# Dependency declarations for the indirect scatters into the sorted-token buffer and the expert-output buffer in DRAM

A Trainium2 kernel in Tile, reviewed for correctness before it was run.

## The reference

~~~python
import numpy as np
import jax
import jax.numpy as jnp
def _softmax(x, axis=-1):
    return jax.nn.softmax(x, axis=axis)
def _gelu(x):
    return jax.nn.gelu(x, approximate=True)
def _silu(x):
    return jax.nn.silu(x)
def _sigmoid(x):
    return jax.nn.sigmoid(x)
def _layernorm(x, axis=-1, eps=1e-05):
    m = jnp.mean(x, axis=axis, keepdims=True)
    v = jnp.var(x, axis=axis, keepdims=True)
    return (x - m) / jnp.sqrt(v + eps)
def _scatter_add(tgt, idx, src, axis=0):
    return tgt.at[idx].add(src)
def _segment_sum(src, seg, n):
    return jax.ops.segment_sum(src, seg, n)
kernel_name = 'mk_sandwich_d1_jaxref_r4_72d827'
def setup_inputs(seed: int=0):
    np.random.seed(seed)
    _w = jnp.asarray
    def _L0_attn_setup():
        import jax, jax.numpy as jnp
        import numpy as np
        D_MODEL = 256
        NUM_HEADS = 16
        D_H = D_MODEL // NUM_HEADS
        BATCH, SEQ = (4, 512)
        key = jax.random.key(seed)
        kx, kq, kk, kv, ko = jax.random.split(key, 5)
        sigma = (2.0 / (D_MODEL + D_MODEL)) ** 0.5
        def trunc(k):
            return jax.random.truncated_normal(k, -3.0, 3.0, (D_MODEL, D_MODEL), dtype=jnp.float32) * sigma
        return {'x': jax.random.normal(kx, (BATCH, SEQ, D_MODEL), dtype=jnp.float32), 'Wq': trunc(kq), 'Wk': trunc(kk), 'Wv': trunc(kv), 'Wo': trunc(ko)}
    _L0_attn_in = _L0_attn_setup()
    def _L0_ffn_setup():
        import jax, jax.numpy as jnp
        import numpy as np
        ALPHA = 1.702
        LIMIT = 7.0
        TOP_K = 2
        key = jax.random.key(seed)
        ks = jax.random.split(key, 4)
        B, S, H, E, I = (2, 256, 256, 8, 512)
        return {'hidden_states': jax.random.normal(ks[0], (B, S, H), jnp.float32), 'router_weight': jax.random.normal(ks[1], (E, H), jnp.float32), 'router_bias': jnp.zeros((E,), jnp.float32), 'gate_up_proj': jax.random.normal(ks[2], (E, H, 2 * I), jnp.float32) * 0.02, 'gate_up_bias': jnp.zeros((E, 2 * I), jnp.float32), 'down_proj': jax.random.normal(ks[3], (E, I, H), jnp.float32) * 0.02, 'down_bias': jnp.zeros((E, H), jnp.float32)}
    _L0_ffn_in = _L0_ffn_setup()
    _d = {'L0_attn_x': _L0_attn_in['x'], 'L0_attn_Wq': _L0_attn_in['Wq'], 'L0_attn_Wk': _L0_attn_in['Wk'], 'L0_attn_Wv': _L0_attn_in['Wv'], 'L0_attn_Wo': _L0_attn_in['Wo'], 'L0_ffn_router_weight': _L0_ffn_in['router_weight'], 'L0_ffn_router_bias': _L0_ffn_in['router_bias'], 'L0_ffn_gate_up_proj': _L0_ffn_in['gate_up_proj'], 'L0_ffn_gate_up_bias': _L0_ffn_in['gate_up_bias'], 'L0_ffn_down_proj': _L0_ffn_in['down_proj'], 'L0_ffn_down_bias': _L0_ffn_in['down_bias']}
    _x0 = _d['L0_attn_x']
    _d['L0_attn_x'] = jax.random.normal(jax.random.fold_in(jax.random.key(seed), 1), (8, 1024, 256), dtype=_x0.dtype)
    del _x0
    return _d
def reference(L0_attn_x, L0_attn_Wq, L0_attn_Wk, L0_attn_Wv, L0_attn_Wo, L0_ffn_router_weight, L0_ffn_router_bias, L0_ffn_gate_up_proj, L0_ffn_gate_up_bias, L0_ffn_down_proj, L0_ffn_down_bias):
    def _L0_attn_ref(x, Wq, Wk, Wv, Wo):
        import jax, jax.numpy as jnp
        import numpy as np
        D_MODEL = 256
        NUM_HEADS = 16
        D_H = D_MODEL // NUM_HEADS
        BATCH, SEQ = (4, 512)
        B, S, D = x.shape
        H, Dh = (NUM_HEADS, D_H)
        q = jnp.einsum('oi,bsi->bso', Wq, x)
        k = jnp.einsum('oi,bsi->bso', Wk, x)
        v = jnp.einsum('oi,bsi->bso', Wv, x)
        q = q.reshape(B, S, H, Dh).transpose(0, 2, 1, 3)
        k = k.reshape(B, S, H, Dh).transpose(0, 2, 1, 3)
        v = v.reshape(B, S, H, Dh).transpose(0, 2, 1, 3)
        scale = 1.0 / jnp.sqrt(jnp.asarray(Dh, dtype=x.dtype))
        score = jnp.einsum('bhnd,bhmd->bhnm', q, k) * scale
        causal = jnp.tril(jnp.ones((S, S), dtype=bool))
        score = jnp.where(causal, score, -jnp.inf)
        attn = jax.nn.softmax(score, axis=-1)
        out = jnp.einsum('bhnm,bhmd->bhnd', attn, v)
        out = out.transpose(0, 2, 1, 3).reshape(B, S, D)
        return jnp.einsum('oi,bsi->bso', Wo, out)
    def _L0_ffn_ref(hidden_states, router_weight, router_bias, gate_up_proj, gate_up_bias, down_proj, down_bias):
        import jax, jax.numpy as jnp
        import numpy as np
        ALPHA = 1.702
        LIMIT = 7.0
        TOP_K = 2
        B, S, H = hidden_states.shape
        E, _, two_I = gate_up_proj.shape
        I = two_I // 2
        flat = hidden_states.reshape(B * S, H)
        logits = flat @ router_weight.T + router_bias
        scores = jax.nn.softmax(logits, axis=-1)
        topk_w, topk_idx = jax.lax.top_k(scores, TOP_K)
        gu = jnp.einsum('th,ehn->ten', flat, gate_up_proj) + gate_up_bias
        gate = jnp.minimum(gu[..., :I], LIMIT)
        up = jnp.clip(gu[..., I:], -LIMIT, LIMIT)
        glu = gate * jax.nn.sigmoid(gate * ALPHA)
        act = (up + 1.0) * glu
        down = jnp.einsum('tei,eih->teh', act, down_proj) + down_bias
        gathered = jnp.take_along_axis(down, topk_idx[:, :, None], axis=1)
        out = (gathered * topk_w[:, :, None]).sum(axis=1)
        return out.reshape(B, S, H)
    x = L0_attn_x
    x = x + _layernorm(_L0_attn_ref(_layernorm(x, axis=-1), L0_attn_Wq, L0_attn_Wk, L0_attn_Wv, L0_attn_Wo), axis=-1)
    x = x + _layernorm(_L0_ffn_ref(_layernorm(x, axis=-1), L0_ffn_router_weight, L0_ffn_router_bias, L0_ffn_gate_up_proj, L0_ffn_gate_up_bias, L0_ffn_down_proj, L0_ffn_down_bias), axis=-1)
    return x
_drawn_inputs = setup_inputs
def setup_inputs(seed=0):
    import zlib
    import numpy as np
    out = dict(_drawn_inputs(seed))
    spreads = {'L0_ffn_router_bias': (0.0, 0.486),
     'L0_ffn_gate_up_bias': (0.0, 0.1),
     'L0_ffn_down_bias': (0.0, 0.1)}
    factors = {}
    for name, (base, spread) in spreads.items():
        noise = np.random.default_rng([zlib.crc32(name.encode()), seed]).standard_normal(out[name].shape)
        drawn = base * np.exp(spread * noise) if base else spread * noise
        out[name] = jnp.asarray(drawn.astype(out[name].dtype))
    for name, factor in factors.items():
        out[name] = (out[name] * factor).astype(out[name].dtype)
    return out
~~~

## The kernel before

This version passed the check below.

~~~python
import itertools
from collections import deque
from contextlib import ExitStack
import concourse.bass as bass
import concourse.tile as tile
from concourse import mybir
from concourse.bass import ds, ts
from concourse.masks import make_identity
from concourse._compat import with_exitstack
F32 = mybir.dt.float32
AF = mybir.ActivationFunctionType
ALU = mybir.AluOpType
AX = mybir.AxisListType
PSUM = bass.MemoryType.PSUM
P = 128
EPS = 1e-5
NEG = -3.0e38
ALPHA = 1.702
LIMIT = 7.0
def lockstep(*gens):
    live = list(gens)
    while live:
        for g in list(live):
            if next(g, "end") == "end":
                live.remove(g)
@with_exitstack
def attn_moe_kernel(
    ctx: ExitStack,
    tc: tile.TileContext,
    x: bass.AP,
    wq: bass.AP,
    wk: bass.AP,
    wv: bass.AP,
    wo: bass.AP,
    router_w: bass.AP,
    router_b: bass.AP,
    gate_up: bass.AP,
    gate_up_b: bass.AP,
    down: bass.AP,
    down_b: bass.AP,
    out: bass.AP,
):
    nc = tc.nc
    B, S, D = x.shape
    H = 16
    DH = D // H
    HS = 32
    HG = P // HS
    NG = H // HG
    VS = DH + 1
    KT = D // P
    NB = S // P
    QC = 512
    NC = S // QC
    E = router_w.shape[0]
    FF = down.shape[1]
    FT = FF // P
    TB = 512
    NT = B * S // TB
    NTB = TB // P
    I32 = mybir.dt.int32
    TOPK = 2
    TS = 256
    TN = TS // P
    R = B * S + TS
    ROWS = E * R + TS
    NTILES = (B * S * TOPK - E) // TS + E
    const = ctx.enter_context(tc.tile_pool(name="const", bufs=1))
    small = ctx.enter_context(tc.tile_pool(name="small", bufs=4))
    dram = ctx.enter_context(tc.tile_pool(name="dram", bufs=1, space=bass.MemoryType.DRAM))
    x1_dram = [
        dram.tile([P, NTB, D], F32, tag=f"x1d{t}", name=f"x1d{t}") for t in range(NT)
    ]
    xs_dram = dram.tile([ROWS, D + 1], F32, name="xsd")
    yt_dram = dram.tile([B * S * TOPK + TS, D], F32, name="ytd")
    bias_dram = dram.tile([E, P, 2 * FT + D], F32, name="biasd")
    x_t = x.rearrange("b (t n p) d -> (b t) p n d", p=P, n=NTB)
    out_t = out.rearrange("b (t n p) d -> (b t) p n d", p=P, n=NTB)
    ident = const.tile([P, P], F32, name="ident")
    make_identity(nc, ident)
    nhalf = const.tile([P, NTB], F32, name="nhalf")
    nc.gpsimd.memset(nhalf, -0.5)
    cmask = const.tile([P, QC], F32, name="cmask")
    nc.gpsimd.memset(cmask, 0.0)
    nc.gpsimd.affine_select(
        out=cmask[:, QC - P :], in_=cmask[:, QC - P :], compare_op=ALU.is_ge, fill=NEG,
        base=0, pattern=[[-1, P]], channel_multiplier=1,
    )
    lower = const.tile([P, NTB, E, E], F32, name="lower")
    nc.gpsimd.memset(lower, 1.0)
    nc.gpsimd.affine_select(
        out=lower, in_=lower, compare_op=ALU.is_gt, fill=0.0,
        base=0, pattern=[[0, NTB], [1, E], [-1, E]], channel_multiplier=0,
    )
    upper = const.tile([P, NTB, E, E], F32, name="upper")
    nc.gpsimd.memset(upper, 1.0)
    nc.gpsimd.affine_select(
        out=upper, in_=upper, compare_op=ALU.is_gt, fill=0.0,
        base=0, pattern=[[0, NTB], [-1, E], [1, E]], channel_multiplier=0,
    )
    before = const.tile([P, P], F32, name="before")
    nc.gpsimd.memset(before, 1.0)
    nc.gpsimd.affine_select(
        out=before, in_=before, compare_op=ALU.is_gt, fill=0.0,
        base=0, pattern=[[1, P]], channel_multiplier=-1,
    )
    ones = const.tile([P, P], F32, name="ones")
    nc.gpsimd.memset(ones, 1.0)
    region = const.tile([P, NTB, E], F32, name="region")
    nc.gpsimd.iota(
        region, pattern=[[0, NTB], [R, E]], base=0, channel_multiplier=0,
        allow_small_or_imprecise_dtypes=True,
    )
    zeros = const.tile([P, TN, D + 1], F32, name="zeros")
    nc.gpsimd.memset(zeros, 0.0)
    nc.gpsimd.iota(
        zeros[:, :, D], pattern=[[P, TN]], base=B * S * TOPK, channel_multiplier=1,
        allow_small_or_imprecise_dtypes=True,
    )
    place = const.tile([P, NTB], F32, name="place")
    nc.gpsimd.iota(
        place, pattern=[[TOPK, NTB]], base=0, channel_multiplier=TOPK * NTB,
        allow_small_or_imprecise_dtypes=True,
    )
    wT = {
        name: const.tile([P, KT, D], F32, name=f"w{name}T") for name in ("q", "k", "v", "o")
    }
    rwT = const.tile([P, KT, E], F32, name="rwT")
    rbias = const.tile([P, NTB, E], F32, name="rbias")
    slots = const.tile([P, NT, TOPK, NTB], I32, name="slots")
    chosen_w = const.tile([P, NT, TOPK, NTB], F32, name="chosen_w")
    count = const.tile([P, E], F32, name="count")
    nc.gpsimd.memset(count, 0.0)
    attn = ExitStack()
    xp = attn.enter_context(tc.tile_pool(name="xload", bufs=2))
    def load_x(b):
        xt = xp.tile([P, NB, D], F32, tag="x", name=f"x_{b}")
        for t in range(NB // NTB):
            nc.sync.dma_start(out=xt[:, ts(t, NTB), :], in_=x_t[b * (NB // NTB) + t])
        return xt
    xs = {0: load_x(0)}
    with tc.tile_pool(name="wprep", bufs=2) as wp, tc.tile_pool(
        name="wprep_ps", bufs=2, space=PSUM
    ) as wps:
        for name, w in (("q", wq), ("k", wk), ("v", wv), ("o", wo)):
            wr = wp.tile([P, KT, D], F32, tag="wr")
            nc.sync.dma_start(out=wr, in_=w.rearrange("(t p) i -> p t i", p=P))
            for kt in range(KT):
                ps = wps.tile([P, KT, P], F32, tag="wps")
                for ot in range(KT):
                    nc.tensor.transpose(ps[:, ot, :], wr[:, ot, ts(kt, P)], ident)
                psf = ps.rearrange("p t o -> p (t o)")
                if name == "q":
                    nc.scalar.activation(wT[name][:, kt, :], psf, AF.Copy, scale=DH**-0.5)
                else:
                    nc.vector.tensor_copy(wT[name][:, kt, :], psf)
        rwr = wp.tile([E, D], F32, tag="rwr")
        nc.sync.dma_start(out=rwr, in_=router_w)
        ps = wps.tile([P, KT, E], F32, tag="wps")
        for kt in range(KT):
            nc.tensor.transpose(ps[:, kt, :], rwr[:, ts(kt, P)], ident[:E, :E])
        nc.vector.tensor_copy(rwT, ps)
        gubr = wp.tile([E * 2 * FT, P], F32, tag="gubr")
        nc.sync.dma_start(out=gubr, in_=gate_up_b.rearrange("e (c p) -> (e c) p", p=P))
        ps = wps.tile([P, E * 2 * FT], F32, tag="wps")
        nc.tensor.transpose(ps, gubr, ident[: E * 2 * FT, : E * 2 * FT])
        bias = wp.tile([P, E, 2 * FT + D], F32, tag="bias")
        nc.vector.tensor_copy(bias[:, :, : 2 * FT], ps.rearrange("p (e c) -> p e c", e=E))
        nc.vector.tensor_scalar(
            bias[:, :, FT : 2 * FT], bias[:, :, FT : 2 * FT], 1.0, None, ALU.add
        )
        for e in range(E):
            nc.sync.dma_start(
                out=bias[:, e, 2 * FT :], in_=down_b[e].partition_broadcast(P)
            )
        nc.sync.dma_start(out=bias_dram.rearrange("e p c -> p e c"), in_=bias)
        for n in range(NTB):
            nc.sync.dma_start(out=rbias[:, n, :], in_=router_b.partition_broadcast(P))
    def ln_stats(src, nb):
        st = small.tile([P, NTB, 6], F32, tag="st", name="st")
        mv = small.tile([P, NTB, 2], F32, tag="mv", name="mv")
        for n in range(nb):
            nc.vector.bn_stats(st[:, n, :], src[:, n, :])
            nc.vector.bn_aggr(mv[:, n, :], st[:, n, :])
        ve = small.tile([P, NTB], F32, tag="ve", name="ve")
        nc.vector.tensor_scalar(
            ve[:, :nb], mv[:, :nb, 1:2].rearrange("p n c -> p (n c)"), EPS, None, ALU.add
        )
        rstd = small.tile([P, NTB], F32, tag="rstd", name="rstd")
        nc.gpsimd.tensor_tensor(rstd[:, :nb], ve[:, :nb], nhalf[:, :nb], ALU.pow)
        return mv, rstd
    def ln_apply(dst, src, mv, rstd, n):
        nc.vector.tensor_scalar(
            dst, src, mv[:, n, 0:1], rstd[:, n : n + 1], ALU.subtract, ALU.mult
        )
    with attn:
        ap1 = attn.enter_context(tc.tile_pool(name="attn1", bufs=1))
        ap2 = attn.enter_context(tc.tile_pool(name="attn2", bufs=2))
        ptp = attn.enter_context(tc.tile_pool(name="pt", bufs=3))
        ps_a = attn.enter_context(tc.tile_pool(name="ps_a", bufs=3, space=PSUM))
        ps_b = attn.enter_context(tc.tile_pool(name="ps_b", bufs=3, space=PSUM))
        ps_v = attn.enter_context(tc.tile_pool(name="ps_v", bufs=1, space=PSUM))
        ps_m = attn.enter_context(tc.tile_pool(name="ps_m", bufs=1, space=PSUM))
        NU = 3
        vps, qPs, kPs = [], [], []
        uns, xnTs = {}, {}
        for i in range(2):
            vp = ap1.tile([P, NB, H * VS + HS - VS], F32, name=f"vpad{i}")
            nc.gpsimd.memset(vp, 1.0)
            vps.append(vp)
        for i in range(NU):
            qPs.append(ap1.tile([P, S], F32, name=f"qP{i}"))
            kp = ap1.tile([P, S], F32, name=f"kP{i}")
            nc.gpsimd.memset(kp, 1.0)
            kPs.append(kp)
        def prep(b):
            xt = xs[b]
            xnT = ap1.tile([P, KT, S], F32, tag="xnT", name=f"xnT_{b}")
            xnTs[b] = xnT
            for t in range(NB // NTB):
                mv, rstd = ln_stats(xt[:, ts(t, NTB), :], NTB)
                yield
                xn = ap2.tile([P, NTB, D], F32, tag="xn", name=f"xn_{b}_{t}")
                for n in range(NTB):
                    ln_apply(xn[:, n, :], xt[:, t * NTB + n, :], mv, rstd, n)
                yield
                for kt in range(KT):
                    ps = ps_m.tile([P, NTB, P], F32, tag="m", name=f"xps_{b}_{t}_{kt}")
                    for n in range(NTB):
                        nc.tensor.transpose(ps[:, n, :], xn[:, n, ts(kt, P)], ident)
                    nc.scalar.copy(xnT[:, kt, ts(t, TB)], ps.rearrange("p n c -> p (n c)"))
                    yield
            for n2 in range(NB // 2):
                ps = ps_m.tile([P, 2, D], F32, tag="m", name=f"vps_{b}_{n2}")
                for k in range(2):
                    for kt in range(KT):
                        nc.tensor.matmul(
                            ps[:, k, :], lhsT=xnT[:, kt, ts(2 * n2 + k, P)], rhs=wT["v"][:, kt, :],
                            start=(kt == 0), stop=(kt == KT - 1),
                        )
                nc.scalar.copy(
                    vps[b % 2][:, ts(n2, 2), : H * VS].rearrange(
                        "p n (h c) -> p n h c", c=VS
                    )[:, :, :, :DH],
                    ps.rearrange("p n (h d) -> p n h d", d=DH),
                )
                yield
        def project(b):
            for g2 in range(NG // 2):
                for name in ("q", "k"):
                    un = ap1.tile([P, S], F32, tag=f"un{name}{g2}", name=f"un{name}_{b}_{g2}")
                    uns[b, g2, name] = un
                    for c in range(NC):
                        ps = ps_m.tile([P, QC], F32, tag="m", name=f"pj{name}_{b}_{g2}_{c}")
                        for kt in range(KT):
                            nc.tensor.matmul(
                                ps, lhsT=wT[name][:, kt, ts(g2, P)], rhs=xnTs[b][:, kt, ts(c, QC)],
                                start=(kt == 0), stop=(kt == KT - 1),
                            )
                        nc.scalar.copy(un[:, ts(c, QC)], ps)
                        yield
        def spread(u):
            b, g = divmod(u, NG)
            for name, dsts in (("q", qPs), ("k", kPs)):
                for hh in range(HG):
                    nc.sync.dma_start(
                        out=dsts[u % NU][ds(hh * HS, DH), :],
                        in_=uns[b, g // 2, name][ds((g % 2 * HG + hh) * DH, DH), :],
                    )
        A_TILES, B_TILES = [], []
        for c in reversed(range(NC)):
            i0, n = c * QC // P, QC // P
            A_TILES += [(i0 + i, cc, QC) for cc in range(c) for i in range(n)]
            A_TILES += [(i0 + i, c, (i + 1) * P) for i in reversed(range(n))]
            B_TILES += [(c, j, max(0, (j - i0) * P)) for j in range(i0 + n)]
        def maxima_tiles(u):
            b, g = divmod(u, NG)
            qP, kP = qPs[u % NU], kPs[u % NU]
            mx = ap2.tile([P, HG, NB, NC], F32, tag="mx", name=f"mx_{u}")
            nc.gpsimd.memset(mx, NEG)
            def rows(c):
                n = QC // P
                nm = ap2.tile([P, HG, n], F32, tag="nm", name=f"nm_{u}_{c}")
                nc.vector.tensor_reduce(nm, mx[:, :, ts(c, n), :], AX.X, ALU.max, negate=True)
                yield
                ps = ps_m.tile([HG * n, P], F32, tag="m", name=f"nmps_{u}_{c}")
                nc.tensor.transpose(ps, nm.rearrange("p h i -> p (h i)"), ident)
                nmT = ap2.tile([HG * n, P], F32, tag="nmT", name=f"nmT_{u}_{c}")
                nc.vector.tensor_copy(nmT, ps)
                for hh in range(HG):
                    nc.sync.dma_start(
                        out=qP[hh * HS + DH : hh * HS + DH + 1, ts(c, QC)].rearrange(
                            "o (i q) -> o i q", q=P
                        ),
                        in_=nmT[ts(hh, n), :],
                    )
                yield
            left = {c: sum(i * P // QC == c for i, _, _ in A_TILES) for c in range(NC)}
            def head(k, hh):
                i, c, w = A_TILES[k]
                r = ds(hh * HS, DH)
                ps = ps_a.tile([P, QC], F32, tag="a", name=f"sa_{u}_{k}_{hh}")
                nc.tensor.matmul(
                    ps[:, :w], lhsT=qP[r, ts(i, P)], rhs=kP[r, ds(c * QC, w)],
                    start=True, stop=True,
                )
                def reduce():
                    m = mx[:, hh, i, c : c + 1]
                    if c == i * P // QC:
                        nc.vector.tensor_tensor_reduce(
                            out=ps[:, :w], in0=ps[:, :w], in1=cmask[:, QC - w :],
                            scale=1.0, scalar=NEG, op0=ALU.add, op1=ALU.max, accum_out=m,
                        )
                    else:
                        nc.vector.tensor_reduce(m, ps[:, :w], AX.X, ALU.max)
                return reduce
            def done(k):
                c = A_TILES[k][0] * P // QC
                left[c] -= 1
                if not left[c]:
                    back.appendleft(rows(c))
            return head, done
        def values_tiles(u):
            b, g = divmod(u, NG)
            qP, kP, vp = qPs[u % NU], kPs[u % NU], vps[b % 2]
            state = {}
            def head(k, hh):
                c, j, off = B_TILES[k]
                if k not in state:
                    state[k] = ptp.tile([P, HG, QC], F32, tag="pT", name=f"pT_{u}_{k}")
                pT = state[k]
                r = ds(hh * HS, VS)
                ps = ps_b.tile([P, QC], F32, tag="b", name=f"sb_{u}_{k}_{hh}")
                nc.tensor.matmul(
                    ps[:, off:], lhsT=kP[r, ts(j, P)], rhs=qP[r, ds(c * QC + off, QC - off)],
                    start=True, stop=True,
                )
                def exps():
                    nc.scalar.activation(pT[:, hh, off:], ps[:, off:], AF.Exp)
                return exps
            def masked(k):
                c, j, off = B_TILES[k]
                if j * P >= c * QC:
                    d = state[k][:, :, off : off + P]
                    nc.gpsimd.affine_select(
                        out=d, in_=d, compare_op=ALU.is_ge, fill=0.0,
                        base=0, pattern=[[0, HG], [1, P]], channel_multiplier=-1,
                    )
            def weighted(k):
                c, j, off = B_TILES[k]
                last = j == (c + 1) * QC // P - 1
                if j == 0:
                    state["av"] = ps_v.tile([P, QC], F32, tag="v", name=f"av_{u}_{c}")
                av, pT = state["av"], state.pop(k)
                for hh in range(HG):
                    nc.tensor.matmul(
                        av[ds(hh * HS, HS), off:],
                        lhsT=vp[:, j, ds((g * HG + hh) * VS, HS)],
                        rhs=pT[:, hh, off:],
                        start=(j == 0), stop=last,
                    )
                if last:
                    avs = ap2.tile([P, QC], F32, tag="avs", name=f"avs_{u}_{c}")
                    nc.scalar.copy(avs, av)
                    back.appendleft(normalize(u, c, avs))
            return head, masked, weighted
        a_toks = {}
        def normalize(u, c, avs):
            b, g = divmod(u, NG)
            n = QC // P
            if (b, c) not in a_toks:
                a_toks[b, c] = ap2.tile([P, n, H, DH], F32, tag=f"atok{c}", name=f"atok_{b}_{c}")
            a = a_toks[b, c]
            ps = ps_m.tile([P, n, P], F32, tag="m", name=f"avt_{u}_{c}")
            for i in range(n):
                nc.tensor.transpose(ps[:, i, :], avs[:, ts(i, P)], ident)
            ph = ps.rearrange("p i (h r) -> p i h r", r=HS)
            rec = ap2.tile([P, n, HG], F32, tag="rec", name=f"rec_{u}_{c}")
            nc.vector.reciprocal(rec, ph[:, :, :, DH : DH + 1].rearrange("p i h o -> p i (h o)"))
            nc.vector.tensor_tensor(
                a[:, :, ts(g, HG), :], ph[:, :, :, :DH],
                rec.unsqueeze(3).to_broadcast([P, n, HG, DH]), ALU.mult,
            )
            if g == NG - 1:
                back.appendleft(finish(b, c))
            yield
        def finish(b, c):
            a = a_toks.pop((b, c)).rearrange("p n h d -> p n (h d)")
            aT = ap2.tile([P, KT, QC], F32, tag="aT", name=f"aT_{b}_{c}")
            for kt in range(KT):
                ps = ps_m.tile([P, NTB, P], F32, tag="m", name=f"aps_{b}_{c}_{kt}")
                for n in range(NTB):
                    nc.tensor.transpose(ps[:, n, :], a[:, n, ts(kt, P)], ident)
                nc.scalar.copy(aT[:, kt, :], ps.rearrange("p n q -> p (n q)"))
                yield
            y = ap2.tile([P, NTB, D], F32, tag="y", name=f"y_{b}_{c}")
            for n2 in range(NTB // 2):
                ps = ps_m.tile([P, 2, D], F32, tag="m", name=f"yps_{b}_{c}_{n2}")
                for k in range(2):
                    for kt in range(KT):
                        nc.tensor.matmul(
                            ps[:, k, :], lhsT=aT[:, kt, ts(n2 * 2 + k, P)], rhs=wT["o"][:, kt, :],
                            start=(kt == 0), stop=(kt == KT - 1),
                        )
                nc.scalar.copy(y[:, ts(n2, 2), :], ps)
                yield
            mv, rstd = ln_stats(y, NTB)
            yield
            for n in range(NTB):
                ln_apply(y[:, n, :], y[:, n, :], mv, rstd, n)
            nc.gpsimd.tensor_tensor(y, y, xs[b][:, ts(c, NTB), :], ALU.add)
            nc.sync.dma_start(out=x1_dram[b * NC + c], in_=y)
            back.appendleft(route(b * NC + c, y))
            yield
        def route(t, x1):
            mv, rstd = ln_stats(x1, NTB)
            yield
            xn = ap2.tile([P, NTB, D + 1], F32, tag="xn2", name=f"xn2_{t}")
            for n in range(NTB):
                ln_apply(xn[:, n, :D], x1[:, n, :], mv, rstd, n)
            yield
            xT = ap1.tile([P, KT, TB], F32, tag="xT", name=f"xT_{t}")
            for kt in range(KT):
                ps = ps_m.tile([P, NTB, P], F32, tag="m", name=f"x2ps_{t}_{kt}")
                for n in range(NTB):
                    nc.tensor.transpose(ps[:, n, :], xn[:, n, ts(kt, P)], ident)
                nc.scalar.copy(xT[:, kt, :], ps.rearrange("p n c -> p (n c)"))
                yield
            lps = ps_m.tile([P, NTB, E], F32, tag="m", name=f"lps_{t}")
            for n in range(NTB):
                for kt in range(KT):
                    nc.tensor.matmul(
                        lps[:, n, :], lhsT=xT[:, kt, ts(n, P)], rhs=rwT[:, kt, :],
                        start=(kt == 0), stop=(kt == KT - 1),
                    )
            lg = ap2.tile([P, NTB, E], F32, tag="lg", name=f"lg_{t}")
            nc.vector.tensor_tensor(lg, lps, rbias, ALU.add)
            mx = small.tile([P, NTB], F32, tag="lmx", name="lmx")
            nc.vector.tensor_reduce(mx, lg, AX.X, ALU.max)
            nc.vector.tensor_tensor(
                lg, lg, mx.unsqueeze(2).to_broadcast([P, NTB, E]), ALU.subtract
            )
            sc = ap2.tile([P, NTB, E], F32, tag="sc", name=f"sc_{t}")
            nc.scalar.activation(
                sc.rearrange("p n e -> p (n e)"), lg.rearrange("p n e -> p (n e)"), AF.Exp
            )
            yield
            sm = small.tile([P, NTB], F32, tag="lsm", name="lsm")
            nc.vector.tensor_reduce(sm, sc, AX.X, ALU.add)
            nc.vector.reciprocal(sm, sm)
            nc.vector.tensor_tensor(
                sc, sc, sm.unsqueeze(2).to_broadcast([P, NTB, E]), ALU.mult
            )
            rank = ap2.tile([P, NTB, E], F32, tag="rank", name=f"rank_{t}")
            s_j = sc.unsqueeze(2).to_broadcast([P, NTB, E, E])
            s_e = sc.unsqueeze(3).to_broadcast([P, NTB, E, E])
            gt = ap1.tile([P, NTB, E, E], F32, tag="gt", name=f"gt_{t}")
            ge = ap1.tile([P, NTB, E, E], F32, tag="ge", name=f"ge_{t}")
            nc.vector.tensor_tensor(gt, s_j, s_e, ALU.is_gt)
            nc.vector.tensor_tensor(ge, s_j, s_e, ALU.is_ge)
            nc.vector.tensor_tensor(gt, gt, upper, ALU.mult)
            nc.vector.tensor_tensor(ge, ge, lower, ALU.mult)
            nc.vector.tensor_tensor(ge, ge, gt, ALU.add)
            nc.vector.tensor_reduce(rank, ge, AX.X, ALU.add)
            yield
            is_r = ap2.tile([P, TOPK, NTB, E], F32, tag="is_r", name=f"is_r_{t}")
            chosen = ap2.tile([P, NTB, E], F32, tag="chosen", name=f"chosen_{t}")
            for r in range(TOPK):
                nc.vector.tensor_scalar(is_r[:, r], rank, float(r), None, ALU.is_equal)
            nc.vector.tensor_scalar(chosen, rank, float(TOPK), None, ALU.is_lt)
            cps = ps_m.tile([P, 2, NTB, E], F32, tag="m", name=f"cps_{t}")
            for k, m in enumerate((before, ones)):
                nc.tensor.matmul(
                    cps[:, k].rearrange("p n e -> p (n e)"), lhsT=m,
                    rhs=chosen.rearrange("p n e -> p (n e)"), start=True, stop=True,
                )
            slot = ap2.tile([P, NTB, E], F32, tag="slot", name=f"slot_{t}")
            nc.vector.tensor_tensor(slot, cps[:, 0], region, ALU.add)
            for n in range(NTB):
                nc.vector.tensor_tensor(slot[:, n, :], slot[:, n, :], count, ALU.add)
                nc.vector.tensor_tensor(count, count, cps[:, 1, n, :], ALU.add)
            yield
            for of, dst in ((slot, slots), (sc, chosen_w)):
                pick = ap2.tile([P, TOPK, NTB, E], F32, tag="pick", name=f"pick_{t}")
                nc.vector.tensor_tensor(
                    pick, is_r, of.unsqueeze(1).to_broadcast([P, TOPK, NTB, E]), ALU.mult
                )
                if dst is slots:
                    sf = ap2.tile([P, TOPK, NTB], F32, tag="sf", name=f"sf_{t}")
                    nc.vector.tensor_reduce(sf, pick, AX.X, ALU.add)
                    nc.vector.tensor_copy(slots[:, t], sf)
                else:
                    nc.vector.tensor_reduce(chosen_w[:, t], pick, AX.X, ALU.add)
            for r in range(TOPK):
                nc.vector.tensor_scalar(
                    xn[:, :, D], place, float(t * TB * TOPK + r), None, ALU.add
                )
                for n in range(NTB):
                    nc.gpsimd.indirect_dma_start(
                        out=xs_dram[:, :],
                        out_offset=bass.IndirectOffsetOnAxis(ap=slots[:, t, r, n : n + 1], axis=0),
                        in_=xn[:, n, :], in_offset=None,
                    )
                yield
        back = deque()
        def pump(n):
            while n and back:
                job = back[0]
                if next(job, "end") == "end":
                    back.remove(job)
                else:
                    n -= 1
        K = len(A_TILES)
        DELAY = 2
        for _ in itertools.chain(prep(0), project(0)):
            pass
        spread(0)
        second, late = None, deque()
        for u in range(B * NG + 1):
            first = None
            if u < B * NG:
                b, g = divmod(u, NG)
                if b + 1 < B:
                    if g == 2:
                        while back:
                            pump(1)
                        xs[b + 1] = load_x(b + 1)
                        back.append(prep(b + 1))
                    if g == 3:
                        while back:
                            pump(1)
                        back.append(project(b + 1))
                if g < NG - 1:
                    spread(u + 1)
                first = maxima_tiles(u)
            for k in range(K):
                for pair in range(2):
                    after = []
                    if first:
                        after += [first[0](k, 2 * pair + i) for i in range(2)]
                    if second:
                        after += [second[0](k, 2 * (1 - pair) + i) for i in range(2)]
                    for f in after:
                        f()
                if first:
                    first[1](k)
                if second:
                    second[1](k)
                    late.append((second[2], k))
                if len(late) > DELAY or (late and not second):
                    f, kk = late.popleft()
                    f(kk)
                pump(2 if back and len(back) > 2 else 1)
            if u < B * NG and g == NG - 1 and b + 1 < B:
                while back:
                    pump(1)
                spread(u + 1)
            second = values_tiles(u) if first else None
        while late:
            f, kk = late.popleft()
            f(kk)
        while back:
            pump(1)
    m1 = ctx.enter_context(tc.tile_pool(name="moe1", bufs=1))
    m2 = ctx.enter_context(tc.tile_pool(name="moe2", bufs=2))
    m3 = ctx.enter_context(tc.tile_pool(name="moe3", bufs=3))
    m4 = ctx.enter_context(tc.tile_pool(name="moe4", bufs=4))
    ps_gu = ctx.enter_context(tc.tile_pool(name="ps_gu", bufs=4, space=PSUM))
    ps_dn = ctx.enter_context(tc.tile_pool(name="ps_dn", bufs=2, space=PSUM))
    ps_x = ctx.enter_context(tc.tile_pool(name="ps_x", bufs=2, space=PSUM))
    cnt = m1.tile([P, E], I32, name="cnt")
    nc.vector.tensor_scalar(cnt, count, float(TS - 1), None, ALU.add)
    nc.vector.tensor_scalar(cnt, cnt, TS.bit_length() - 1, None, ALU.logical_shift_right)
    ntile = m1.tile([P, E], F32, name="ntile")
    nc.vector.tensor_copy(ntile, cnt)
    ends = m1.tile([P, E], F32, name="ends")
    nc.vector.tensor_copy(ends, ntile)
    for e in range(1, E):
        nc.vector.tensor_tensor(
            ends[:, e : e + 1], ends[:, e - 1 : e], ntile[:, e : e + 1], ALU.add
        )
    step = m1.tile([P, E], F32, name="step")
    nc.vector.tensor_scalar(step, ntile, float(-TS), float(R), ALU.mult, ALU.add)
    itile = m1.tile([P, NTILES, E], F32, name="itile")
    nc.gpsimd.iota(
        itile, pattern=[[1, NTILES], [0, E]], base=0, channel_multiplier=0,
        allow_small_or_imprecise_dtypes=True,
    )
    past = m1.tile([P, NTILES, E], F32, name="past")
    nc.vector.tensor_tensor(
        past, itile, ends.unsqueeze(1).to_broadcast([P, NTILES, E]), ALU.is_ge
    )
    tab = m1.tile([P, 2, NTILES], F32, name="tab")
    nc.vector.tensor_reduce(tab[:, 0], past, AX.X, ALU.add)
    nc.vector.tensor_scalar(tab[:, 0], tab[:, 0], float(E - 1), None, ALU.min)
    nc.vector.tensor_tensor(
        past, past, step.unsqueeze(1).to_broadcast([P, NTILES, E]), ALU.mult
    )
    nc.vector.tensor_reduce(tab[:, 1], past, AX.X, ALU.add)
    nc.vector.scalar_tensor_tensor(
        tab[:, 1], itile[:, :, 0], float(TS), tab[:, 1], ALU.mult, ALU.add
    )
    nc.vector.tensor_scalar(tab[:, 1], tab[:, 1], float(E * R), None, ALU.min)
    itab = m1.tile([P, 2, NTILES], I32, name="itab")
    nc.vector.tensor_copy(itab, tab)
    tail = m1.tile([P, E], F32, name="tail")
    nc.vector.tensor_tensor(tail, count, region[:, 0, :], ALU.add)
    itail = m1.tile([P, E], I32, name="itail")
    nc.vector.tensor_copy(itail, tail)
    def loaded(ap, most):
        return nc.values_load(
            ap, engines=[mybir.EngineType.SP], min_val=0, max_val=most,
            skip_runtime_bounds_check_because="tables made on the chip from counts of tokens",
        )
    def rows(dram_tile, at):
        return dram_tile[ds(at, TS), :].rearrange("(n p) d -> p n d", p=P)
    nc.sync.dma_start(out=rows(xs_dram, E * R), in_=zeros)
    for e in range(E):
        at = loaded(itail[0:1, e : e + 1], E * R)
        nc.sync.dma_start(out=rows(xs_dram, at), in_=zeros)
    def load_tile(i):
        e = loaded(itab[0:1, 0, i : i + 1], E - 1)
        at = loaded(itab[0:1, 1, i : i + 1], E * R)
        xs_sb = m4.tile([P, TN, D + 1], F32, tag="xs", name=f"xs_{i}")
        nc.sync.dma_start(out=xs_sb, in_=rows(xs_dram, at))
        wg = m3.tile([P, KT, 2 * FF], F32, tag="wg", name=f"wg_{i}")
        nc.sync.dma_start(
            out=wg, in_=gate_up[ds(e, 1), :, :].rearrange("o (t p) f -> p (o t) f", p=P)
        )
        bs = m4.tile([P, 2 * FT + D], F32, tag="bs", name=f"bs_{i}")
        nc.sync.dma_start(
            out=bs, in_=bias_dram[ds(e, 1), :, :].rearrange("o p c -> p (o c)")
        )
        wd = m4.tile([P, FT, D], F32, tag="wd", name=f"wd_{i}")
        nc.sync.dma_start(
            out=wd, in_=down[ds(e, 1), :, :].rearrange("o (t p) d -> p (o t) d", p=P)
        )
        return xs_sb, wg, bs, wd
    def turned(i, xs_sb):
        ps = ps_x.tile([P, KT, TS], F32, tag="x", name=f"xtps_{i}")
        for kt in range(KT):
            for n in range(TN):
                nc.tensor.transpose(ps[:, kt, ts(n, P)], xs_sb[:, n, ts(kt, P)], ident)
        xT = m2.tile([P, KT, TS], F32, tag="xsT", name=f"xsT_{i}")
        nc.scalar.copy(xT, ps)
        return xT
    def hidden(i, xT, wg, bs, act):
        for f in range(FT):
            ps = ps_gu.tile([P, 2, TS], F32, tag="gu", name=f"gu_{i}_{f}")
            for half in range(2):
                for kt in range(KT):
                    nc.tensor.matmul(
                        ps[:, half, :],
                        lhsT=wg[:, kt, ds(half * FF + f * P, P)],
                        rhs=xT[:, kt, :],
                        start=(kt == 0), stop=(kt == KT - 1),
                    )
            gt = m3.tile([P, TS], F32, tag="gate", name=f"gate_{i}_{f}")
            nc.vector.tensor_scalar(
                gt, ps[:, 0, :], bs[:, f : f + 1], LIMIT, ALU.add, ALU.min
            )
            sg = m3.tile([P, TS], F32, tag="sig", name=f"sig_{i}_{f}")
            nc.scalar.activation(sg, gt, AF.Sigmoid, scale=ALPHA)
            up = m3.tile([P, TS], F32, tag="up", name=f"up_{i}_{f}")
            nc.vector.tensor_scalar(
                up, ps[:, 1, :], bs[:, FT + f : FT + f + 1], LIMIT + 1.0, ALU.add, ALU.min
            )
            nc.gpsimd.tensor_tensor(sg, sg, gt, ALU.mult)
            nc.vector.scalar_tensor_tensor(
                act[:, f, :], up, 1.0 - LIMIT, sg, ALU.max, ALU.mult
            )
            yield
    def lower_half(i, act, wd, bs, xs_sb):
        ps = ps_dn.tile([P, TN, D], F32, tag="dn", name=f"dn_{i}")
        for n in range(TN):
            for f in range(FT):
                nc.tensor.matmul(
                    ps[:, n, :], lhsT=act[:, f, ts(n, P)], rhs=wd[:, f, :],
                    start=(f == 0), stop=(f == FT - 1),
                )
            yield
        y = m2.tile([P, TN, D], F32, tag="ys", name=f"ys_{i}")
        nc.vector.tensor_tensor(
            y, ps, bs[:, 2 * FT :].unsqueeze(1).to_broadcast([P, TN, D]), ALU.add
        )
        to = m2.tile([P, TN], I32, tag="to", name=f"to_{i}")
        nc.vector.tensor_copy(to, xs_sb[:, :, D])
        for n in range(TN):
            nc.gpsimd.indirect_dma_start(
                out=yt_dram[:, :],
                out_offset=bass.IndirectOffsetOnAxis(ap=to[:, n : n + 1], axis=0),
                in_=y[:, n, :], in_offset=None,
            )
        yield
    AHEAD = 2
    loads = {i: load_tile(i) for i in range(AHEAD)}
    xTs = {0: turned(0, loads[0][0])}
    behind = None
    for i in range(NTILES):
        if i + AHEAD < NTILES:
            loads[i + AHEAD] = load_tile(i + AHEAD)
        xs_sb, wg, bs, wd = loads.pop(i)
        act = m2.tile([P, FT, TS], F32, tag="act", name=f"act_{i}")
        streams = [hidden(i, xTs.pop(i), wg, bs, act)]
        if behind is not None:
            streams.append(behind)
        lockstep(*streams)
        if i + 1 < NTILES:
            xTs[i + 1] = turned(i + 1, loads[i + 1][0])
        behind = lower_half(i, act, wd, bs, xs_sb)
    lockstep(behind)
    def load_both(t):
        x1 = m3.tile([P, NTB, D], F32, tag="x1", name=f"x1_{t}")
        nc.sync.dma_start(out=x1, in_=x1_dram[t])
        yy = m3.tile([P, NTB, TOPK, D], F32, tag="yy", name=f"yy_{t}")
        nc.sync.dma_start(
            out=yy,
            in_=yt_dram[ds(t * TB * TOPK, TB * TOPK), :].rearrange(
                "(p n r) d -> p n r d", p=P, n=NTB
            ),
        )
        return x1, yy
    both = {t: load_both(t) for t in range(2)}
    for t in range(NT):
        if t + 2 < NT:
            both[t + 2] = load_both(t + 2)
        x1, yy = both.pop(t)
        acc = m2.tile([P, NTB, D], F32, tag="acc", name=f"acc_{t}")
        for n in range(NTB):
            nc.scalar.activation(
                acc[:, n, :], yy[:, n, 0, :], AF.Copy, scale=chosen_w[:, t, 0, n : n + 1]
            )
            nc.vector.scalar_tensor_tensor(
                acc[:, n, :], yy[:, n, 1, :], chosen_w[:, t, 1, n : n + 1], acc[:, n, :],
                ALU.mult, ALU.add,
            )
        mv, rstd = ln_stats(acc, NTB)
        for n in range(NTB):
            ln_apply(acc[:, n, :], acc[:, n, :], mv, rstd, n)
        o = m2.tile([P, NTB, D], F32, tag="o", name=f"o_{t}")
        nc.gpsimd.tensor_tensor(o, acc, x1, ALU.add)
        nc.sync.dma_start(out=out_t[t], in_=o)
_INS = [
    "L0_attn_x", "L0_attn_Wq", "L0_attn_Wk", "L0_attn_Wv", "L0_attn_Wo",
    "L0_ffn_router_weight", "L0_ffn_router_bias", "L0_ffn_gate_up_proj",
    "L0_ffn_gate_up_bias", "L0_ffn_down_proj", "L0_ffn_down_bias",
]
_OUTS = [((8, 1024, 256), "float32")]
def kernel(**inputs):
    import numpy as _np
    import concourse.bacc as _bacc
    import concourse.tile as _tile
    from concourse import mybir as _mybir
    from concourse.bass_utils import run_bass_kernel_spmd as _run
    nc = _bacc.Bacc("TRN2", target_bir_lowering=False, num_devices=1)
    arrays, args = {}, []
    for name in _INS:
        a = _np.ascontiguousarray(inputs[name])
        arrays[f"in_{name}_dram"] = a
        args.append(
            nc.dram_tensor(
                f"in_{name}_dram", a.shape, _mybir.dt.from_np(a.dtype), kind="ExternalInput"
            ).ap()
        )
    for i, (shape, dtype) in enumerate(_OUTS):
        dt = _mybir.dt.from_np(_np.dtype(dtype))
        args.append(nc.dram_tensor(f"out_{i}_dram", shape, dt, kind="ExternalOutput").ap())
    with _tile.TileContext(nc) as tc:
        attn_moe_kernel(tc, *args)
    r = _run(nc, [arrays], core_ids=[0])
    got = tuple(r.results[0][f"out_{i}_dram"] for i in range(len(_OUTS)))
    return got[0]
~~~

## The change

The indirect DMAs that scatter tokens into `xs_dram` and expert results into `yt_dram` name the whole DRAM tensor as output, so Tile orders each one behind the one before it. Every scatter goes to rows chosen by a routing table, so the change puts the scatters of each buffer in a group whose members need not wait for one another. A helper `apart` makes the declaration and adds the DMA to its group. Dependencies on the loads that read the buffers are meant to stay, and the DMA completion waits between scatters go away.

~~~diff
--- before.py
+++ after.py
@@ -175,8 +175,11 @@
             )
         nc.sync.dma_start(out=bias_dram.rearrange("e p c -> p e c"), in_=bias)
         for n in range(NTB):
             nc.sync.dma_start(out=rbias[:, n, :], in_=router_b.partition_broadcast(P))
+    def apart(put, group):
+        tc.declare_no_dep(put.ins, group=group, reason="scatters to different rows")
+        tc.add_to_no_dep_group(group, put.ins)
     def ln_stats(src, nb):
         st = small.tile([P, NTB, 6], F32, tag="st", name="st")
         mv = small.tile([P, NTB, 2], F32, tag="mv", name="mv")
         for n in range(nb):
@@ -495,13 +498,14 @@
                 nc.vector.tensor_scalar(
                     xn[:, :, D], place, float(t * TB * TOPK + r), None, ALU.add
                 )
                 for n in range(NTB):
-                    nc.gpsimd.indirect_dma_start(
+                    put = nc.gpsimd.indirect_dma_start(
                         out=xs_dram[:, :],
                         out_offset=bass.IndirectOffsetOnAxis(ap=slots[:, t, r, n : n + 1], axis=0),
                         in_=xn[:, n, :], in_offset=None,
                     )
+                    apart(put, "xs")
                 yield
         back = deque()
         def pump(n):
             while n and back:
@@ -685,13 +689,14 @@
         )
         to = m2.tile([P, TN], I32, tag="to", name=f"to_{i}")
         nc.vector.tensor_copy(to, xs_sb[:, :, D])
         for n in range(TN):
-            nc.gpsimd.indirect_dma_start(
+            put = nc.gpsimd.indirect_dma_start(
                 out=yt_dram[:, :],
                 out_offset=bass.IndirectOffsetOnAxis(ap=to[:, n : n + 1], axis=0),
                 in_=y[:, n, :], in_offset=None,
             )
+            apart(put, "yt")
         yield
     AHEAD = 2
     loads = {i: load_tile(i) for i in range(AHEAD)}
     xTs = {0: turned(0, loads[0][0])}
~~~

## The check

The check is the build for the chip, then a run in the instruction-level simulator with its race detector on. The run must end, and the outputs must be finite and agree with the reference within bounds. The ways it can end:

A. it passes
B. a data race: two accesses to the same memory (SBUF, PSUM or DRAM) that nothing orders, a PSUM bank conflict among them
C. a semaphore race: a wait that different increments can meet, or an increment or clear that is not ordered with a wait and can change what the wait sees
D. deadlock or hang: instructions wait on each other for ever, whether the build finds the cycle, the simulator stops, or the run times out
E. NaN or inf turns up in an output or on the way
F. wrong values: finite, but they differ from the reference by more than the check allows
G. a read of memory that was never written or still holds another tile's data, or an access out of bounds
H. the build refuses the kernel: no space, an operand or instruction that the hardware rules do not allow, or a check of the builder such as low-precision accumulation
I. the chip stops the program with an error

## The review, before the run

The arithmetic is unchanged. Only the ordering among scatters to `xs_dram` and among scatters to `yt_dram` is removed, so the claim "scatters to different rows" must hold for both.

**xs rows.** A slot is `region[e]`, plus the running `count`, plus the number of earlier chosen partitions from `before`. `count` advances by `cps[:, 1, n, :]` after each `n`, and a token's two choices fall in different experts. All 16*2*4 = 128 scatters therefore write distinct rows. R = 8448 exceeds the 8192 possible tokens, and 8R = 67584 is exact in fp32. This group's claim holds.

**xn reuse.** Writing `xn[:, :, D]` for r=1 must wait for the r=0 scatters that read `xn`. That is a Vector write against DMA reads, not an edge between group members, so it stays. The two buffers of tag `xn2` likewise wait for their readers.

**xs readers.** The `zeros` writes and `load_tile` must now wait for every scatter. Before, the last scatter stood for all of them through the chain. If Tile's access history keeps only the last whole-tensor writer, early tiles could be loaded before other scatters land. The review relies here on the group being handled as a set.

**yt rows.** `to` is column D of the loaded tile. Real rows carry `t*TB*TOPK + place + r`, which is unique below 16384. Padding rows carry what `zeros` holds: `base=B * S * TOPK, pattern=[[P, TN]], channel_multiplier=1`. That is 16384+j for j = 0..255, and every copy of `zeros` holds the same numbers.

The same block is stored at each expert's tail and at row E*R. Every padded tile therefore scatters into the same 256 spare rows of `yt_dram`.

NTILES is 16376//256 + 8 = 71. The tiles actually used number 64 plus total padding/256, about 68 for ordinary counts. The remaining tiles are clamped by `float(E * R), None, ALU.min`. Each one reads the zero block and writes rows 16384..16511 with n=0 and 16512..16639 with n=1. Expert 7's last, partly filled tile sits just before them and also writes from row 16384 up. Consecutive tiles i and i+1 at the end of the loop thus write the same DRAM rows.

**What still orders them.** `y` and `to` come from `m2` with two buffers. `y_{i+2}` waits for scatter i, so tiles two apart are ordered. Tiles i and i+1 use different buffers, and no wait of scatter i+1 reaches scatter i's completion. Issue from one GpSimd queue is not enough: the Trainium skill's "DMA: Bandwidth & Descriptors" says DMAs on one queue are not ordered in their writes without a completion semaphore. The old whole-tensor edge supplied that wait, and `apart(put, "yt")` removes it.

**Values.** `load_both` reads only rows below 16384. Whichever write wins in the spare rows, the output is the same, so a numeric failure is unlikely. A race detector objects to the unordered writes regardless.

**Within one tile.** The n=0 and n=1 scatters never share a row, since j is distinct across a tile's 256 rows.

**Uninitialised reads.** The zero blocks still cover each tail and E*R before the loads, so padding indices stay in bounds: the largest is 16639 of 16640 rows.

**Space, PSUM, semaphores.** No tile, bank or engine instruction is added. Semaphores are still Tile's, though more scatters may be in flight.

**Builder.** `declare_no_dep` is called before the first `add_to_no_dep_group` of a group. That is a small risk if the group must already exist.

The least trusted place is `apart(put, "yt")` over the spare rows. It would pass only if the detector honours the declaration, treats the queue as ordered, or does not follow indirect rows.

A 0.30, B 0.59, C 0.02, D 0.01, E 0.01, F 0.02, G 0.02, H 0.02, I 0.01

Forecast: B.

## The result

The version failed with a data race.

~~~text
RaceCondition: Single-core race (core 0)
WRITE(ytd_80) without proper synchronization with prior op WRITE(ytd_80) that updates DMASW2_49 to 544, but this WRITE only waited on DMASW2_49 >= 528. Both are SDMA packets (numbered per (queue, engine) ring, over the whole run, in the order their producers registered them): prior is packet #266 on SWDGE queue 0 (qPoolDynamic) engine 0; current is packet #268 on SWDGE queue 0 (qPoolDynamic) engine 0: same ring (engine 0), but no packet from #266 up to (not including) #268 carries DMB or WB, and a bit on the later packet itself orders nothing before it. Remedy: DMB or WB on the earlier packet  [cut]
Prior Instruction I-23519 :  PL DMACopy wait:S[DVE_49]>=3930 out=[dt.float32@ytd_80_set:[[256, 16640], [1, 256]]] in=[dt.float32@ys_69_23513_set:[[512, 128], [1, 256]], dt.int32@to_69_23515_set:[[2, 128], [1, 1]], R[Pool_last_index_23517]] queue=qPoolDynamic mode=Copy oob_is_err=True cce_op=AluOpType.bypass single_packet=False ant_dge_precooked=False  update:S[DMASW2_49]+=16
Current Instruction I-23551 :  PL DMACopy wait:S[DVE_49]>=3937 out=[dt.float32@ytd_80_set:[[256, 16640], [1, 256]]] in=[dt.float32@ys_70_23545_set:[[512, 128], [1, 256]], dt.int32@to_70_23547_set:[[2, 128], [1, 1]], R[Pool_last_index_23549]] queue=qPoolDynamic mode=Copy oob_is_err=True cce_op=AluOpType.bypass single_packet=False ant_dge_precooked=False  update:S[DMASW4_49]+=16
~~~

## The repair

A later version passed the same check. Against the failing version:

~~~diff
--- before.py
+++ after.py
@@ -72,7 +72,7 @@
         dram.tile([P, NTB, D], F32, tag=f"x1d{t}", name=f"x1d{t}") for t in range(NT)
     ]
     xs_dram = dram.tile([ROWS, D + 1], F32, name="xsd")
-    yt_dram = dram.tile([B * S * TOPK + TS, D], F32, name="ytd")
+    yt_dram = dram.tile([B * S * TOPK + NTILES * TS, D], F32, name="ytd")
     bias_dram = dram.tile([E, P, 2 * FT + D], F32, name="biasd")
     x_t = x.rearrange("b (t n p) d -> (b t) p n d", p=P, n=NTB)
     out_t = out.rearrange("b (t n p) d -> (b t) p n d", p=P, n=NTB)
@@ -688,7 +688,11 @@
             y, ps, bs[:, 2 * FT :].unsqueeze(1).to_broadcast([P, TN, D]), ALU.add
         )
         to = m2.tile([P, TN], I32, tag="to", name=f"to_{i}")
-        nc.vector.tensor_copy(to, xs_sb[:, :, D])
+        far = m2.tile([P, TN], F32, tag="far", name=f"far_{i}")
+        nc.vector.tensor_scalar(
+            far, xs_sb[:, :, D], float(B * S * TOPK), float(i * TS), ALU.is_ge, ALU.mult
+        )
+        nc.vector.tensor_tensor(to, far, xs_sb[:, :, D], ALU.add)
         for n in range(TN):
             put = nc.gpsimd.indirect_dma_start(
                 out=yt_dram[:, :],
~~~

## Which parts matter

Each of these was run through the same check:

- only the part of the repair at lines 75 to 75 (from `yt_dram = dram.tile([B * S * TOPK + TS, D], F32, name="ytd")`) of the failing version: failed with a data race, as before

## Why

**The shared rows.** The change puts every scatter to `yt_dram` in one no-dependency group with `apart(put, "yt")`, which is sound only if no two of them that nothing else orders write the same row. Real rows meet that condition: each token choice has its own number below B*S*TOPK = 16384. Padding rows do not. Their numbers come from `zeros`, filled with `base=B * S * TOPK, pattern=[[P, TN]], channel_multiplier=1`, which is 16384+j for j = 0..255.

The same block is stored at each expert's tail and at row E*R. NTILES is 16376//256 + 8 = 71, a bound on the tiles needed. Trips past the needed count are clamped by `float(E * R), None, ALU.min`, so each reads the block at E*R. Such a trip writes rows 16384..16511 with its first scatter and 16512..16639 with its second.

**The message.** The operands name `ys_69`, `to_69` and `ys_70`, `to_70`. Since names are `f"ys_{i}"`, these are the last two trips.

The counts fit if each scatter is one packet on engine 0 and the DMASW semaphores take the Pool scatters in turn by eights:
- There are 128 scatters to `xs_dram`, so trip 69's first scatter is number 128 + 138 = 266, and trip 70's first is 268.
- 266 mod 8 = 2, and it is the 34th use of DMASW2: 34*16 = 544.
- The value the later write had waited for, 528, is the 33rd use, number 258, which is trip 65's first scatter.

That wait is explained by the `y` buffers. `m2` has two, so `y_67` waits for trip 65's scatters, and Vector order carries this on to trip 70. `y_70` waits directly for trip 68. Nothing carries trip 69's completion to trip 70, and the tool adds that the shared ring orders nothing between the two packets. Both scatters are n=0, consistent with the same rows from 16384 up.

**The repair.** The index lines compute `far` = (number ≥ 16384) * i*TS and add it to the number. Padding in trip i now goes to 16384 + 256i + j, so each trip owns its own 256 spare rows. The largest is 16384 + 17920 + 255 = 34559, the last row of the enlarged tensor, and is exact in fp32. Real rows add zero and keep their places.

This is a cure: the declaration is still there, and its premise is now true. The detector evidently judges by the rows actually written, since the repaired version passes with the `yt` scatters still in their group.

Line 75 alone was run and failed as before, because the indices still collide. It only makes room. The index lines alone are not run; from trip 1 on their padding would pass row 16639, and the scatters show `oob_is_err=True`.

**Not involved.** The `xs` group was left as it was and the repaired version passes. The review's fear that readers of `xs_dram` would miss earlier scatters was not borne out in that run.

**Not settled.** The runs do not show how many tiles were really needed, so trip 69 may be a partly filled tile or a clamped one. Removing only `apart(put, "yt")`, which should restore the old ordering, is not run.

## On a chip

The writes would be truly unordered on a chip: the Trainium skill's page "DMA: Bandwidth & Descriptors" says that DMAs on the same engine and queue are not ordered in their writes without a completion wait. By the code the output should not change, because `load_both` reads only rows below 16384 and the contested rows are never read. No chip run is shown.

## The review in hindsight

The review named the fault and the letter. The deciding step was to test "scatters to different rows" separately for each buffer, and on padding rows as well as real ones. Following `zeros` through `xs_sb[:, :, D]` into `to` showed that every padded tile aims at the same 256 rows, and counting `m2`'s two buffers showed that adjacent trips stay unordered. The tool then named trips 69 and 70.

Its estimate of about 68 used tiles is neither confirmed nor refuted by the report. Its doubt about readers of `xs_dram` was fairly raised and left open; the repaired version later passed with that group in place. It rightly held that a detector would still object; that the values would not suffer follows from the code, but no comparison of the failing version's output is shown.

## What to carry to other kernels

When a change declares that writes need no order because they go to different places, list every index the writes can carry, including padding, dummy and clamped trips that share a dump area. Rows that nobody reads still count as a write conflict to the race detector. Giving each trip its own dump rows, with both the space and the indices changed, made the declaration true here; space alone did not. A rotation of two source buffers, as for `y` here, orders trips two apart; by itself it does not order neighbours.
